# A change to a kernel

A Trainium2 kernel in Tile for eight cores. Each change is traced through the code before it is run; then its result is given, and at the end why.

## The inputs

From the reference program:

~~~python
kernel_name = 'mk_adaln_d1_jaxref_r8_2bd802'
~~~

The reference program's inputs, by name, type and shape, before any split over the cores:

~~~text
L0_attn_x: bfloat16 [8, 512, 128]
L0_attn_Wqkv: bfloat16 [384, 128]
L0_attn_bqkv: bfloat16 [384]
L0_attn_Wout: bfloat16 [128, 128]
L0_attn_bout: bfloat16 [128]
L0_attn_gamma: bfloat16 [128]
L0_attn_beta: bfloat16 [128]
L0_ffn_ln1_w: bfloat16 [128]
L0_ffn_ln1_b: bfloat16 [128]
L0_ffn_w_qkv: bfloat16 [128, 384]
L0_ffn_w_proj: bfloat16 [128, 128]
L0_ffn_ln2_w: bfloat16 [128]
L0_ffn_ln2_b: bfloat16 [128]
L0_ffn_gate_w: bfloat16 [128, 8]
L0_ffn_gate_b: bfloat16 [8]
L0_ffn_w1: bfloat16 [8, 128, 512]
L0_ffn_w2: bfloat16 [8, 512, 128]
L0_c: bfloat16 [8, 128]
L0_wmod: bfloat16 [128, 768]
~~~

## The kernel

This version passes the check below. Parts that the changes do not touch are left out, as marked.

~~~python
import random
import numpy as np
import concourse.bass as bass
import concourse.tile as tile
from concourse import mybir
F32 = mybir.dt.float32
BF = mybir.dt.bfloat16
FH = mybir.dt.float16
U32 = mybir.dt.uint32
A = mybir.AluOpType
AF = mybir.ActivationFunctionType
PSUM = bass.MemoryType.PSUM
P = 128
NT = 4
H = 16
HE = 8
# ... lines 17 to 30 stand in the diff
    def __getitem__(self, k):
        return self.t[k]
class Clock:
    def __init__(self, warm):
        self.ticks, self.warm = {}, warm
    def stream(self, t, dur, cols, fixed=False):
        rem, ticks, warm = dur, self.ticks, self.warm
        while True:
            k = int((t + TICK0) / TICK)
            f = 1.0 if fixed or ticks.get(k - 1, 0) < warm else 0.615 if ticks.get(k - 2, 0) >= warm else 0.5
            can = ((k + 1) * TICK - TICK0 - t) / f
            if can >= rem:
                ticks[k] = ticks.get(k, 0) + cols * rem / dur
                return t + rem * f
            ticks[k] = ticks.get(k, 0) + cols * can / dur
            rem -= can
            t = (k + 1) * TICK - TICK0 + 1e-6
class Sched:
# ... lines 49 to 59 stand in the diff
        lastw, readers, users = {}, {}, {}
        for o in ops:
            pred = set()
            for k in o["r"]:
                pred.update(lastw.get(k, ()))
                readers.setdefault(k, []).append(o["i"])
# ... lines 66 to 75 left out
            for k in o["ps"]:
                users.setdefault(k, []).append(o["i"])
            o["new"] = [k for k in o["w"] if isinstance(k, PTile) and users[k] == [o["i"]]]
            o["pred"] = pred
            o["t0"] = max([self.avail.get(k, 0.0) for k in o["r"] if isinstance(k, str)] + [0.0])
        self.users = users
        self.nuse = {k: len(v) for k, v in users.items()}
        self.succ = [[] for _ in ops]
# ... lines 84 to 90 stand in the diff
            self.cpl[i] = o["dur"] + max([self.cpl[j] + self.lat(i, j) for j in self.succ[i]] + [0.0])
    def choose(self, on):
# ... lines 93 to 104 stand in the diff
        rt = [o["t0"] for o in ops]
        ready = {e: [] for e in ("pe", "act", "dve", "pool", "dma")}
        for o in ops:
            if not o["pred"]:
                ready[E[o["i"]]].append(o["i"])
        free = dict.fromkeys(ready, 0.0)
        slots = {p: [0.0] * n for p, (_, n) in self.pools.items()}
        where, start, order = {}, [0.0] * len(ops), []
        left = dict(self.nuse)
        end = 0.0
        clk = Clock(warm)
        todo = len(ops)
        while todo:
            todo -= 1
            best = None
            for e, lst in ready.items():
# ... lines 121 to 132 left out
                te = max(free[e], min(cand)[0])
# ... lines 134 to 137 left out
            if best is None:
                return 1e9, None, None, None
            te, _, i = best
            o = ops[i]
            for k in o["new"]:
                where[k] = min((x, n) for n, x in enumerate(slots[k.pool]) if x is not None)[1]
                slots[k.pool][where[k]] = None
# ... lines 145 to 151 stand in the diff
            ready[E[i]].remove(i)
            order.append(i)
            for k in o["ps"]:
                left[k] -= 1
                if left[k] == 0:
                    slots[k.pool][where[k]] = fin + 0.1
# ... lines 158 to 163 left out
    def replay(self, order, where, warm, pe=1.0):
        ops, clk = self.ops, Clock(warm)
        rt = [o["t0"] for o in ops]
        free = dict.fromkeys(("pe", "act", "dve", "pool", "dma"), 0.0)
        slots = {}
        left = dict(self.nuse)
        for i in order:
            o = ops[i]
            e = self.E[i]
# ... lines 173 to 179 stand in the diff
                if left[k] == 0:
                    slots[k.pool, where[k]] = fin + 0.15
            for j in self.succ[i]:
                rt[j] = max(rt[j], fin + self.lat(i, j))
        return max(free.values())
    def cost(self, extra=None):
# ... lines 186 to 193 stand in the diff
        movable = [o["i"] for o in self.ops if o["alt"]]
# ... lines 195 to 204 stand in the diff
                    new[i] += rnd.gauss(0, 6)
            elif kind < 0.75:
                a = rnd.randrange(n)
                d = rnd.gauss(0, 5)
                for i in range(a, min(n, a + rnd.randrange(2, 40))):
                    new[i] += d
            else:
                t, e, d = rnd.randrange(NT), rnd.choice(("pe", "act", "dve", "pool")), rnd.gauss(0, 3)
                for o in self.ops:
                    if o["tile"] == t and o["eng"] == e:
                        new[o["i"]] += d
            v = self.cost(new)
            if v <= best:
                best, ex, on = v, new, non
        self.choose(on)
        return best, ex
    def run(self, rounds=0):
        self.prepare()
        _, ex = self.search(rounds) if rounds else (0, None)
        end, order, where, start = self.plan(ex)
        ops, users = self.ops, self.users
        for i in order:
            o = ops[i]
            o["start"] = start[i]
            for k in o["new"]:
                k.t = self.pools[k.pool][0].tile(k.shape, k.dt, name=f"{k.pool}{where[k]}")
            o["alt_on"] = self.on[i]
            (o["alt"][2] if self.on[i] else o["fn"])()
        self.end = end
# ... lines 234 to 245 left out
def _consts():
    ident = np.eye(P, dtype=np.float32)
    causal = np.triu(np.ones((64, 64), np.float32))
    causal = np.concatenate([causal, causal], axis=0)
# ... lines 250 to 252 left out
    code = np.concatenate([ident * (e + 1) - 1 for e in range(NE)], axis=1)
    iota8 = np.tile(np.arange(NE, dtype=np.float32), (P, 1))
    sel = np.zeros((NR, NR, P), np.float32)
    for r in range(NR):
        sel[r, r] = 1
# ... lines 258 to 268 left out
def kernel(tc, ins, outs):
    nc = tc.nc
    out = outs[0]
    I = {k[3:]: v for k, v in ins.items()}
    x, c = I["attn_x"], I["c"]
    tabs = [nc.inline_tensor(t, name=n) for t, n in zip(_consts(), ("t_id", "t_sel", "t_mask", "t_code"))]
    from contextlib import ExitStack
    with ExitStack() as st:
        cp = st.enter_context(tc.tile_pool(name="cp", bufs=1))
        wk = st.enter_context(tc.tile_pool(name="wk", bufs=NT))
        sp = st.enter_context(tc.tile_pool(name="sp", bufs=1, space=PSUM))
        mp = st.enter_context(tc.tile_pool(name="mp", bufs=1, space=PSUM))
        sch = Sched({"m": (mp, 4), "s": (sp, 2)})
        op, ptile = sch.op, sch.ptile
        def load(shape, dt, name, src, eng=nc.sync):
            t = cp.tile(shape, dt, name=name)
            eng.dma_start(out=t[:], in_=src)
            return t
        def row(v, r=1):
            return v[:].rearrange("(r d) -> r d", r=r)
        def col(v):
            return v.rearrange("(p o) -> p o", o=1)
        veca = cp.tile([len(ROWS_A), P], BF, name="veca")
        vecc = cp.tile([len(ROWS_C), P], BF, name="vecc")
        nc.gpsimd.memset(veca[:], 1.0)
        vecb = cp.tile([len(ROWS_B), P], BF, name="vecb")
        nc.gpsimd.memset(vecb[:], 0.0)
        xt = load([P, NT, P], BF, "xt", x[0].rearrange("(t p) d -> p t d", p=P))
        ccol = load([P, 1], BF, "ccol", col(c[0]), nc.scalar)
        wmod = load([P, 6 * P], BF, "wmod", I["wmod"][:], nc.scalar)
        ident_t = load([P, P], FH, "ident", tabs[0][:])
# ... lines 300 to 308 stand in the diff
        nc.sync.dma_start(out=lncol[:, 0:1], in_=col(I["ffn_ln1_w"]))
        nc.sync.dma_start(out=lncol[:, 1:2], in_=col(I["ffn_ln1_b"]))
        w2qkv = load([P, 3 * P], BF, "w2qkv", I["ffn_w_qkv"][:])
        wproj = load([P, P], BF, "wproj", I["ffn_w_proj"][:])
        nc.sync.dma_start(out=vecb[0:1, :], in_=row(I["ffn_ln2_w"]))
        nc.sync.dma_start(out=vecb[1:2, :], in_=row(I["ffn_ln2_b"]))
        nc.sync.dma_start(out=vecb[2:3, 0:NE], in_=row(I["ffn_gate_b"]))
        gw = load([P, NE], BF, "gw", I["ffn_gate_w"][:])
        codes = load([P, NE + NE * P], FH, "codes", tabs[3][:])
        w1 = load([P, NE, 512], BF, "w1", I["ffn_w1"].rearrange("e d h -> d e h"))
        w2 = cp.tile([P, 4, NE, P], BF, name="w2")
# ... lines 320 to 326 stand in the diff
        ident = ident_t[:]
        def sel(r, n=P):
            k = next(len(rows) for rows in (ROWS_A, ROWS_B, ROWS_C) if r in rows)
            return sel_t[0:k, RI[r] * P:RI[r] * P + n]
        seq = sel_t[:, NR * P + P:]
        causal = masks[:, 0:64]
        hmd = masks[:, 64:64 + 512].rearrange("p (j t) -> p j t", j=4)
        bd = masks[:, 576:576 + 144]
        iota8 = codes[:, 0:NE]
        code = codes[:, NE:NE + NE * P]
        nhalf = cp.tile([P, 4], F32, name="nhalf")
        nc.gpsimd.memset(nhalf[:], -0.5)
        V, G, S, T = nc.vector, nc.gpsimd, nc.scalar, nc.tensor
# ... lines 340 to 343 left out
        scb = cp.tile([P, P], FH, name="scb")
        lncf = cp.tile([P, 2], F32, name="lncf")
        mb = cp.tile([P, 4, P], F32, name="mb")
        gg = cp.tile([P, 2, P], F32, name="gg")
        sg = cp.tile([P, 2, P], F32, name="sg")
        gam = cp.tile([P, P], F32, name="gam")
# ... lines 350 to 362 stand in the diff
            op("dve", 0.07, lambda: V.scalar_tensor_tensor(out=sc[:], in0=th[:], scalar=1.0, in1=ccol[:], op0=A.add, op1=A.mult), ["th", "ccol"], ["sc"])
            wp = ptile("m", [P, 3, P])
            def f():
                for j in range(3):
                    T.matmul(wp[:, j, :], wq_n[:, j, :], ident, start=(j == 0), stop=(j == 2))
            op("pe", 0.6, f, ["wq_n", "ident"], [wp])
            op("act", 0.37, lambda: S.copy(wT[:], wp[:]), [wp], ["wT"], alt=("dve", 0.46, lambda: V.tensor_copy(out=wT[:], in_=wp[:])))
            mo_ = ptile("m", [P, 2])
            def f():
                for j in range(2):
                    T.matmul(mo_[:, j:j + 1], wmod[:, j * P:(j + 1) * P], sc[:], start=(j == 0), stop=(j == 1))
            op("pe", 0.2, f, ["wmod", "sc"], [mo_])
            def f():
                V.tensor_scalar(out=mods[:, 0:1], in0=mo_[:, 0:1], scalar1=0.5, scalar2=None, op0=A.mult)
                V.tensor_scalar(out=mods[:, 1:2], in0=mo_[:, 1:2], scalar1=0.5, scalar2=1.0, op0=A.mult, op1=A.add)
# ... lines 378 to 381 left out
            op("act", 0.48, lambda: S.activation(mb[:], mbp[:], AF.Copy, scale=0.5), [mbp], ["mb"])
            def clamp(k, src):
                nm = f"g{k}"
                op("pool", 0.6, lambda: G.tensor_scalar(out=sg[:, k, :], in0=src, scalar1=0.0, scalar2=2.0, op0=A.is_ge, op1=A.mult), ["mb"], ["s" + nm], alt=("dve", 0.2, lambda: V.tensor_scalar(out=sg[:, k, :], in0=src, scalar1=0.0, scalar2=2.0, op0=A.is_ge, op1=A.mult)))
                op("pool", 0.26, lambda: G.tensor_scalar(out=sg[:, k, :], in0=sg[:, k, :], scalar1=-1.0, scalar2=1.0, op0=A.add, op1=A.mult), ["s" + nm], ["s" + nm], alt=("dve", 0.13, lambda: V.tensor_scalar(out=sg[:, k, :], in0=sg[:, k, :], scalar1=-1.0, scalar2=1.0, op0=A.add, op1=A.mult)))
                op("pool", 0.4, lambda: G.tensor_tensor(out=gg[:, k, :], in0=sg[:, k, :], in1=src, op=A.mult), ["s" + nm, "mb"], [nm], alt=("dve", 0.2, lambda: V.tensor_tensor(out=gg[:, k, :], in0=sg[:, k, :], in1=src, op=A.mult)))
# ... lines 388 to 414 stand in the diff
                if i == 0:
                    op("pool", 0.26, lambda: G.tensor_scalar(out=cb1[:], in0=mb[:, 2, :], scalar1=1.0, scalar2=1.0, op0=A.add, op1=A.mult), ["mb"], ["cb1"])
                    op("pool", 0.13, lambda: G.tensor_copy(out=lncf[:], in_=lncol[:]), ["lncol"], ["lncf"])
            vbp = ptile("m", [P, 2, P])
            def f():
                for k, r in enumerate(("ln2w", "ln2b")):
                    T.matmul(vbp[:, k, :], sel(r), vecb[:], start=(k == 0), stop=(k == 1))
# ... lines 422 to 424 left out
        def rstd(tag, src_keys, stat, scale=None, eps=1e-5, sch=sch):
# ... lines 426 to 434 left out
        def ln_stats(tag, keys, src, sch=sch):
# ... lines 436 to 442 left out
        hT = cp.tile([P, NT, P], FH, name="hT")
        qk = cp.tile([P, NT, 2, P], FH, name="qk")
        vones = cp.tile([P, NT, H, 9], FH, name="vones")
        nc.gpsimd.memset(vones[:, :, :, 8:9], 1.0)
        v2 = cp.tile([P, NT, H, 9], FH, name="v2")
        nc.gpsimd.memset(v2[:, :, :, 8:9], 1.0)
# ... lines 449 to 455 stand in the diff
        fin = cp.tile([P, NT, P], BF, name="fin")
        every = cp.tile([P, NT, 8, P], BF, name="every")
        def stage_a(i):
            sch.tile = i
            n = str(i)
            mu, mk, rs, rk = ln_stats("x", ["xt"], lambda: xt[:, i, :])
            xh = wk.tile([P, P], FH, name="xh")
# ... lines 463 to 467 left out
            def f():
                T.matmul(qkp[:, 0:2, :], veca[:], seq, start=True, stop=False)
                T.matmul(qkp[:, 2, :], sel("bv"), veca[:], start=False, stop=False)
            op("pe", 0.37, f, ["veca", "sel", "xh" + n], [qkp], cols=18)
            def f():
                for j in range(2):
                    T.matmul(qkp[:, j, :], wT[:, j, :], hT[:, i, :], start=False, stop=False)
                T.matmul(qkp[:, 2, :], hT[:, i, :], wT[:, 2, :], start=False, stop=True)
# ... lines 476 to 486 left out
            am = wk.tile([P, 4, 4, 64], BF, name="am", bufs=3)
            for half in range(2):
                sps = ptile("s", [P, 2, 8, 64])
                def f(half=half, sps=sps):
                    for s in range(2):
                        for j in range(4):
                            for g2 in range(2):
                                g = 2 * half + g2
# ... lines 495 to 503 stand in the diff
                for t in range(i):
                    T.matmul(kv[:], ktok[:, t, :], vones[:, t].rearrange("p h f -> p (h f)")[:, None, :].to_broadcast([P, 2, 144]), start=(t == 0), stop=False)
                T.matmul(kv[:, 1, :], ktok[0:64, i, :], vones[0:64, i].rearrange("p h f -> p (h f)"), start=(i == 0), stop=True)
            op("pe", 0.23 + 0.3 * i, f, [f"ktok{t}" for t in range(i + 1)] + [f"vones{t}" for t in range(i + 1)], [kv])
            kvs = wk.tile([P, 2, 144], BF, name="kvs")
            op("dve", 0.369 if i else 0.22, lambda: V.tensor_tensor(out=kvs[:, ss[0]:2, :], in0=kv[:, ss[0]:2, :], in1=bd[:, None, :].to_broadcast([P, len(ss), 144]), op=A.mult),
               [kv, "masks"], ["kvs" + n])
            av = ptile("m", [P, H, 9])
            for half in range(2):
                def f(half=half):
                    avf = av[:].rearrange("p h f -> p (h f)")
                    if half == 0:
                        for s in ss:
                            T.matmul(avf[64 * s:64 * s + 64], qk[:, i, 0, 64 * s:64 * s + 64], kvs[:, s, :], start=True, stop=False)
                    for s in range(2):
                        r = slice(64 * s, 64 * s + 64)
                        for h in range(8 * half, 8 * half + 8):
                            T.matmul(av[r, h, :], am[r, h // 4, h % 4, :], vones[r, i, h, :], start=(half == 0 and h == 0 and s not in ss), stop=(h == H - 1))
# ... lines 522 to 526 left out
            op("dve", 0.202, lambda: V.tensor_tensor(out=ao[:], in0=av[:, :, 0:8], in1=den[:, :, None].to_broadcast([P, H, HE]), op=A.mult), [av, "dena" + n], ["aoa" + n])
            aTp = ptile("m", [P, P], FH)
            aT = wk.tile([P, P], FH, name="aTa")
            op("pe", 0.15, lambda: T.transpose(aTp[:], ao[:].rearrange("p h f -> p (h f)"), ident), ["aoa" + n], [aTp], cols=128)
            op("act", 0.158, lambda: S.copy(aT[:], aTp[:]), [aTp], ["aTa" + n], alt=("dve", 0.2, lambda: V.tensor_copy(out=aT[:], in_=aTp[:])))
            ops_ = ptile("m", [P, 2, P])
# ... lines 533 to 539 stand in the diff
            rs1, rk1 = rstd("o", ["ssq" + n], ssq[:], scale=1.0 / P)
            op("dve", 0.263, lambda: V.scalar_tensor_tensor(out=x1[:, i, :], in0=ops_[:, 1, :], scalar=rs1, in1=xb[:, i, :], op0=A.mult, op1=A.add), [ops_, rk1, "xb" + n], ["x1" + n])
            mu2, mk2, rs2, rk2 = ln_stats("1", ["x1" + n], lambda: x1[:, i, :])
            t2 = wk.tile([P, P], F32, name="t2")
            op("dve", 0.263, lambda: V.scalar_tensor_tensor(out=t2[:], in0=x1[:, i, :], scalar=mu2, in1=cb1[:], op0=A.subtract, op1=A.mult), ["x1" + n, mk2, "cb1"], ["t2" + n])
            op("dve", 0.263, lambda: V.scalar_tensor_tensor(out=h2h[:, i, :], in0=t2[:], scalar=rs2, in1=mb[:, 1, :], op0=A.mult, op1=A.add), ["t2" + n, rk2, "mb"], ["h2h" + n])
# ... lines 546 to 549 left out
            xnT = wk.tile([P, P], FH, name="xnT")
            op("pe", 0.15, lambda: T.transpose(hhT[:], hh[:], ident), ["hh" + n], [hhT], cols=128)
            op("act", 0.344, lambda: S.activation(xnT[:], hhT[:], AF.Identity, scale=lncf[:, 0:1], bias=lncf[:, 1:2]), [hhT, "lncf"], ["xnT" + n], alt=("dve", 0.325, lambda: V.tensor_scalar(out=xnT[:], in0=hhT[:], scalar1=lncf[:, 0:1], scalar2=lncf[:, 1:2], op0=A.mult, op1=A.add)))
            qp = ptile("m", [P, 3, P])
            def f():
                T.matmul(qp[:, 1, :], w2qkv[:, P:2 * P], xnT[:], start=True, stop=False)
                T.matmul(qp[:, 0, :], w2qkv[:, 0:P], xnT[:], start=False, stop=False)
# ... lines 557 to 568 stand in the diff
            sch.tile = qt
# ... lines 570 to 580 stand in the diff
        def stage_b(i, cc, sch, native, redo=False):
            op, ptile = sch.op, sch.ptile
            sch.tile = i
            n = str(i)
            acc = ptile("m", [P, H, 9])
            for part in [range(k, k + 1) for k in range(NT)]:
# ... lines 587 to 593 stand in the diff
            op("dve", 0.165, lambda: V.reciprocal(out=den[:], in_=acc[:, :, 8]), [acc], ["denb" + n])
            op("dve", 0.202, lambda: V.tensor_tensor(out=ao[:], in0=acc[:, :, 0:8], in1=den[:, :, None].to_broadcast([P, H, HE]), op=A.mult), [acc, "denb" + n], ["aob" + n])
            if not redo:
                lim = wk.tile([P, H], F32, name="lim")
                op("pool", 0.16, lambda: G.tensor_scalar(out=lim[:], in0=den[:], scalar1=1.0 / DEN_MAX, scalar2=1.0, op0=A.is_ge, op1=A.mult), ["denb" + n], ["lim" + n])
                op("pool", 0.16, lambda: G.tensor_scalar(out=good[:, i, :], in0=den[:], scalar1=1.0 / DEN_MIN, scalar2=1.0, op0=A.is_le, op1=A.mult), ["denb" + n], ["good" + n])
                op("pool", 0.2, lambda: G.tensor_tensor(out=good[:, i, :], in0=good[:, i, :], in1=lim[:], op=A.mult), ["lim" + n, "good" + n], ["good" + n])
# ... lines 601 to 605 left out
            def f():
                T.matmul(h3[:], ident, h2h[:, i, :], start=True, stop=False)
                T.matmul(h3[:], aT[:], wproj[:], start=False, stop=True)
# ... lines 609 to 617 left out
            op("dve", 0.198, lambda: V.tensor_copy(out=xT[:], in_=xTp[:]), [xTp], ["xT3" + n], alt=("act", 0.158, lambda: S.copy(xT[:], xTp[:])))
            lg = ptile("m", [P, NE])
            def f():
                T.matmul(lg[:], sel("gate_b"), vecb[:, 0:NE], start=True, stop=False)
                T.matmul(lg[:], xT[:], gw[:], start=False, stop=True)
            op("pe", 0.25, f, ["xT3" + n, "vecb", "sel"], [lg], cols=8)
            mx = wk.tile([P, 8], F32, name="mx")
# ... lines 625 to 631 stand in the diff
            for hf in range(2):
                xmp = ptile("m", [P, 4, P])
                op("pe", 0.43, lambda hf=hf, xmp=xmp: T.matmul(xmp[:], xn[:], dg[:, 4 * hf:4 * hf + 4, :], start=True, stop=True), ["xn" + n, "dg" + n], [xmp], cols=512)
                if hf == 0:
                    op("dve", 0.602, lambda xmp=xmp: V.tensor_copy(out=xm[:, 0:4, :], in_=xmp[:]), [xmp], [f"xm{n}0"], alt=("act", 0.478, lambda xmp=xmp: S.copy(xm[:, 0:4, :], xmp[:])))
                else:
                    op("act", 0.478, lambda xmp=xmp: S.copy(xm[:, 4:8, :], xmp[:]), [xmp], [f"xm{n}1"], alt=("dve", 0.602, lambda xmp=xmp: V.tensor_copy(out=xm[:, 4:8, :], in_=xmp[:])))
# ... lines 639 to 641 left out
                def f(ch=ch):
                    for e in range(NE):
                        T.matmul(hp[:, ch, :], w1[:, e, ch * P:(ch + 1) * P], xm[:, e, :], start=(ch == 0 and e == 0), stop=(ch == 3 and e == NE - 1))
                op("pe", 0.86, f, [f"xm{n}0", f"xm{n}1", "w1"], [hp], cols=1024)
            g = wk.tile([P, 4, P], BF, name="g")
            if native:
                op("act", 0.478, lambda: S.activation(g[:], hp[:], AF.Gelu_apprx_tanh), [hp, "exp", "tanh"], ["g" + n])
            else:
                sq = wk.tile([P, 4, P], F32, name="sq", bufs=1)
                op("act", 0.478, lambda: S.activation(sq[:], hp[:], AF.Square), [hp], ["sq" + n])
# ... lines 652 to 658 stand in the diff
                for c2 in range(2):
                    def f(hf=hf, yq=yq, c2=c2):
                        for ch in range(2 * c2, 2 * c2 + 2):
                            T.matmul(yq[:], g[:, ch, :], w2[:, ch, 4 * hf:4 * hf + 4, :], start=(ch == 0), stop=(ch == 3))
                    op("pe", 0.855, f, ["g" + n, "w2"], [yq], cols=1024)
                def masked(hf=hf, yq=yq):
# ... lines 665 to 670 left out
            def f():
                T.matmul(mo[:], aT[:], wproj[:], start=True, stop=False)
                T.matmul(mo[:], ident, h2h[:, i, :], start=False, stop=False)
                for e in range(NE):
                    plain = ymop[e // 4]["alt_on"] == (e < 4)
                    T.matmul(mo[:], dg[:, e, :] if plain else ident, ym[:, e, :], start=False, stop=(e == NE - 1))
# ... lines 677 to 682 left out
            def f():
                cc.remote_dma_broadcast_einops(every[:, i], fin[:, i, :], remote_sem=cc.sems[i], repeat="R p f -> S p R f")
                cc.wait_inc(cc.sems[i], 16, acquire=[every[:, i]])
                nc.sync.dma_start(out=out[:, i * P:(i + 1) * P, :].rearrange("r p d -> p r d"), in_=every[:, i])
# ... lines 687 to 694 left out
        def verdict(cc):
            def f():
                with nc.allow_low_precision(reason="small counts"):
                    V.tensor_reduce(out=good1[:], in_=good[:].rearrange("p t h -> p (t h)"), axis=mybir.AxisListType.X, op=A.add)
            op("dve", 0.15, f, [f"good{i}" for i in range(NT)], ["good1"])
            def f():
                cc.remote_dma_broadcast_einops(good8[:], good1[:], remote_sem=cc.sems[NT], repeat="R p f -> S p R f")
                cc.wait_inc(cc.sems[NT], 16, acquire=[good8[:]])
            op("pool", 0.3, f, ["good1"], ["good8"])
            bp = ptile("m", [P, 8])
            op("pe", 0.2, lambda: T.matmul(bp[:], onesp[:], good8[:].rearrange("p r o -> p (r o)"), start=True, stop=True), ["good8"], [bp])
            op("dve", 0.1, lambda: V.tensor_reduce(out=goodi[:], in_=bp[:], axis=mybir.AxisListType.X, op=A.min), [bp], ["goodi"])
        def exact(i):
            for h in range(H):
                g, j = h // 4, h % 4
# ... lines 710 to 716 stand in the diff
                V.tensor_scalar(out=nm[:], in0=mx[:], scalar1=-8 ** -0.5, scalar2=None, op0=A.mult)
                pe_ = wk.tile([P, NT, P], BF, name="prow", bufs=2)
                S.activation(pe_[:].rearrange("p a b -> p (a b)"), sv, AF.Exp, bias=nm[:], scale=8 ** -0.5)
# ... lines 720 to 730 stand in the diff
            for i in range(NT):
# ... lines 732 to 738 stand in the diff
                    again = Sched(sch.pools)
                    exact(i)
                    stage_b(i, cc, again, False, redo=True)
                    again.emit()
                cc.remote_dma_broadcast_einops(whole[:], fin[:].rearrange("p t f -> p (t f)"), remote_sem=cc.sems[NT + 1], repeat="R p x -> S p R x")
# ... lines 744 to 746 left out
~~~

## The check

Each version is built for the chip and then run in the instruction-level simulator with its race detector on. The run must end, and the outputs must be finite and agree with the reference within bounds. A version can fail by a data race, a semaphore race, a deadlock, NaN or inf, wrong values, a read of memory that it has not written, or a refusal by the build. The simulator fills memory that was never written with NaN and refuses most reads of bytes that still belong to an earlier tile. Tile gives a tile its slot at its first write; tiles of one tag take their slots in the order in which the code first writes them, while other ready work may be reordered; a deadlock over slots is found when the kernel is built.

## Change 1, to the kernel above

~~~diff
--- before.py
+++ after.py
@@ -17,14 +17,15 @@
 NE = 8
 ROWS_A = ["bq", "bk", "bv", "one", "eps", "eps2"]
 ROWS_B = ["ln2w", "ln2b", "gate_b"]
-ROWS_C = ["bout", "gamma", "beta"]
+ROWS_C = ["gamma", "beta"]
 RI = {n: i for rows in (ROWS_A, ROWS_B, ROWS_C) for i, n in enumerate(rows)}
 NR = len(ROWS_A)
 EPS = 1e-4 * 8 ** 0.5
 SHIFT = 72.0
 DEN_MIN, DEN_MAX = 1e-31, 1e31
-TILE_BIAS = 2.5
-TICK, TICK0, WARM = 3.4133, 1.6, 3500
+BIAS_A, TILE_BIAS = 2.5, 5
+LATE = 0
+TICK, TICK0, WARM = 3.4133, 1.6, 3250
 class PTile:
     def __init__(self, pool, shape, dt):
         self.pool, self.shape, self.dt, self.t = pool, shape, dt, None
@@ -49,11 +50,11 @@
     JOINT = ("exp", "tanh")
     OUT = {"pe": 0.2, "act": 0.19, "dve": 0.14, "pool": 0.09, "dma": 1.3}
     def __init__(self, pools):
-        self.pools, self.ops, self.avail, self.tile = pools, [], {}, 0
+        self.pools, self.ops, self.avail, self.tile, self.first = pools, [], {}, 0, True
     def ptile(self, pool, shape, dt=F32):
         return PTile(pool, shape, dt)
     def op(self, eng, dur, fn, r=(), w=(), cols=0, fixed=False, alt=None):
-        self.ops.append(dict(eng=eng, dur=dur, fn=fn, r=list(r), w=list(w), tile=self.tile, i=len(self.ops), cols=cols, fixed=fixed, alt=alt, alt_on=False))
+        self.ops.append(dict(eng=eng, dur=dur, fn=fn, r=list(r), w=list(w), tile=self.tile, i=len(self.ops), cols=cols, fixed=fixed, alt=alt, alt_on=False, late=False, first=self.first, link=None))
         return self.ops[-1]
     def prepare(self):
         ops = self.ops
@@ -84,7 +85,7 @@
         for o in ops:
             for p in o["pred"]:
                 self.succ[p].append(o["i"])
-        self.choose([False] * len(ops))
+        self.choose([bool(o["alt"]) and len(o["alt"]) > 3 and o["late"] for o in ops])
         self.cpl = [0.0] * len(ops)
         for o in reversed(ops):
             i = o["i"]
@@ -93,12 +94,13 @@
         self.on = on
         self.E = [o["alt"][0] if c else o["eng"] for o, c in zip(self.ops, on)]
         self.D = [o["alt"][1] if c else o["dur"] for o, c in zip(self.ops, on)]
+        self.C = [o["alt"][3] if c and len(o["alt"]) > 3 else o["cols"] for o, c in zip(self.ops, on)]
     def lat(self, i, j):
         a, b = self.E[i], self.E[j]
         return (1.1 if b == "dma" else 0.0) + (self.OUT[a] if a != b or a == "dve" else 0.0)
     def plan(self, extra=None, warm=WARM):
         ops, E, D, lat = self.ops, self.E, self.D, self.lat
-        prio = [self.cpl[o["i"]] - TILE_BIAS * o["tile"] for o in ops]
+        prio = [self.cpl[o["i"]] - (BIAS_A if o["first"] else TILE_BIAS) * o["tile"] for o in ops]
         if extra:
             prio = [p + e for p, e in zip(prio, extra)]
         npred = [len(o["pred"]) for o in ops]
@@ -145,7 +147,7 @@
             start[i] = te
             fin = te + D[i]
             if E[i] == "pe":
-                fin = clk.stream(te, D[i], o["cols"], o["fixed"])
+                fin = clk.stream(te, D[i], self.C[i], o["fixed"])
             o["rdur"] = fin - te
             end = max(end, fin)
             free[E[i]] = fin
@@ -173,7 +175,7 @@
             te = max(free[e], rt[i])
             for k in o["new"]:
                 te = max(te, slots.get((k.pool, where[k]), 0.0))
-            fin = clk.stream(te, o["dur"] * pe, o["cols"], o["fixed"]) if e == "pe" else te + self.D[i]
+            fin = clk.stream(te, self.D[i] * pe, self.C[i], o["fixed"]) if e == "pe" else te + self.D[i]
             free[e] = fin
             for k in o["ps"]:
                 left[k] -= 1
@@ -186,8 +188,8 @@
         end, order, where, _ = self.plan(extra)
         if order is None:
             return end
-        return 0.5 * (self.replay(order, where, 3300) + self.replay(order, where, 4500, 1.04)) + 0.1 * end
-    def search(self, rounds, seed=2):
+        return 0.5 * (self.replay(order, where, 3200) + self.replay(order, where, 3500, 1.02)) + 0.1 * end
+    def search(self, rounds, seed=1):
         rnd = random.Random(seed)
         n = len(self.ops)
         best, ex, on = self.cost(), [0.0] * n, self.on
@@ -195,10 +197,12 @@
         for _ in range(rounds):
             new, non = list(ex), on
             kind = rnd.random()
-            if rnd.random() < 0.3:
+            if movable and rnd.random() < 0.3:
                 non = list(on)
                 for i in rnd.sample(movable, rnd.randrange(1, 3)):
-                    non[i] = not non[i]
+                    for k in (i, self.ops[i]["link"]):
+                        if k is not None:
+                            non[k] = not non[k]
             self.choose(non)
             if kind < 0.4:
                 for i in rnd.sample(range(n), 3):
@@ -300,9 +304,9 @@
         wq_n = load([P, 3, P], BF, "wq_n", I["attn_Wqkv"].rearrange("(j p) d -> p j d", p=P))
         nc.sync.dma_start(out=veca[0:3, :], in_=row(I["attn_bqkv"], 3))
         sel_t = load([NR, NR * P + P + 2 * P], FH, "sel_t", tabs[1][:])
-        nc.sync.dma_start(out=vecc[0:1, :], in_=row(I["attn_bout"]))
-        nc.sync.dma_start(out=vecc[1:2, :], in_=row(I["attn_gamma"]))
-        nc.sync.dma_start(out=vecc[2:3, :], in_=row(I["attn_beta"]))
+        nc.sync.dma_start(out=vecc[0:1, :], in_=row(I["attn_gamma"]))
+        nc.sync.dma_start(out=vecc[1:2, :], in_=row(I["attn_beta"]))
+        bocol = load([P, 1], BF, "bocol", col(I["attn_bout"]))
         wo_n = load([P, P], BF, "wo_n", I["attn_Wout"][:])
         masks = load([P, P * 4 + 64 + 144], FH, "masks", tabs[2][:])
         lncol = cp.tile([P, 2], BF, name="lncol")
@@ -320,7 +324,7 @@
         for cc_ in range(4):
             nc.sync.dma_start(out=w2[:, cc_], in_=I["ffn_w2"][:, cc_ * P:(cc_ + 1) * P, :].rearrange("e p d -> p e d"))
         sch.avail.update({"xt": 2.9, "ccol": 3.3, "wmod": 4.5, "ident": 3.4, "wq_n": 4.3, "veca": 5.2, "sel": 5.6, "vecc": 6.6,
-                          "wo_n": 7.0, "masks": 7.6, "lncol": 8.5, "w2qkv": 9.0, "wproj": 9.5, "vecb": 11.0, "codes": 12.0,
+                          "bocol": 6.8, "wo_n": 7.0, "masks": 7.6, "lncol": 8.5, "w2qkv": 9.0, "wproj": 9.5, "vecb": 11.0, "codes": 12.0,
                           "w1": 16.0, "w2": 20.0})
         onesp = cp.tile([P, P], FH, name="onesp")
         nc.gpsimd.memset(onesp[:], 1.0)
@@ -350,13 +354,12 @@
         gbe = cp.tile([P, P], F32, name="gbe")
         cb1 = cp.tile([P, P], F32, name="cb1")
         xb = cp.tile([P, NT, P], F32, name="xb")
-        va = cp.tile([P, 3, P], F32, name="va")
+        va = cp.tile([P, 2, P], F32, name="va")
         vb = cp.tile([P, 2, P], F32, name="vb")
         wof = cp.tile([P, P], F32, name="wof")
         wo2 = cp.tile([P, 2, P], FH, name="wo2")
-        wsum = cp.tile([P, 2], F32, name="wsum")
+        cen = cp.tile([P, P], FH, name="cen")
         bof = cp.tile([1, P], F32, name="bof")
-        bsum = cp.tile([1, 2], F32, name="bsum")
         bo2 = cp.tile([1, 2, P], FH, name="bo2")
         def setup():
             op("act", 0.1, lambda: S.activation(th[:], ccol[:], AF.Tanh, scale=0.5), ["ccol"], ["th"])
@@ -388,27 +391,26 @@
                 op("pool", 0.49, lambda: G.tensor_scalar(out=gg[:, k, :], in0=gg[:, k, :], scalar1=0.25, scalar2=None, op0=A.max), [nm], [nm], alt=("dve", 0.13, lambda: V.tensor_scalar(out=gg[:, k, :], in0=gg[:, k, :], scalar1=0.25, scalar2=None, op0=A.max)))
                 op("pool", 0.4, lambda: G.tensor_tensor(out=gg[:, k, :], in0=sg[:, k, :], in1=gg[:, k, :], op=A.mult), ["s" + nm, nm], [nm], alt=("dve", 0.2, lambda: V.tensor_tensor(out=gg[:, k, :], in0=sg[:, k, :], in1=gg[:, k, :], op=A.mult)))
             clamp(0, mb[:, 0, :])
-            vap = ptile("m", [P, 3, P])
-            def f():
-                for k, r in enumerate(("gamma", "beta", "bout")):
-                    T.matmul(vap[:, k, :], sel(r), vecc[:], start=(k == 0), stop=(k == 2))
-            op("pe", 0.6, f, ["vecc", "sel"], [vap])
-            op("act", 0.37, lambda: S.copy(va[:], vap[:]), [vap], ["va"], alt=("dve", 0.46, lambda: V.tensor_copy(out=va[:], in_=vap[:])))
+            vap = ptile("m", [P, 2, P])
+            def f():
+                for k, r in enumerate(("gamma", "beta")):
+                    T.matmul(vap[:, k, :], sel(r), vecc[:], start=(k == 0), stop=(k == 1))
+            op("pe", 0.4, f, ["vecc", "sel"], [vap])
+            op("act", 0.27, lambda: S.copy(va[:], vap[:]), [vap], ["va"], alt=("dve", 0.33, lambda: V.tensor_copy(out=va[:], in_=vap[:])))
             op("pool", 0.41, lambda: G.tensor_tensor(out=gam[:], in0=gg[:, 0, :], in1=va[:, 0, :], op=A.mult), ["g0", "va"], ["gam"], alt=("dve", 0.2, lambda: V.tensor_tensor(out=gam[:], in0=gg[:, 0, :], in1=va[:, 0, :], op=A.mult)))
-            wop = ptile("m", [P, P])
-            op("pe", 0.22, lambda: T.matmul(wop[:], wo_n[:], ident, start=True, stop=True), ["wo_n", "ident"], [wop])
-            def f():
-                V.tensor_reduce(out=wsum[:, 0:1], in_=wop[:], axis=mybir.AxisListType.X, op=A.add)
-                V.tensor_reduce(out=bsum[:, 0:1], in_=va[0:1, 2, :], axis=mybir.AxisListType.X, op=A.add)
-                V.tensor_scalar(out=wsum[:, 1:2], in0=wsum[:, 0:1], scalar1=1.0 / P, scalar2=None, op0=A.mult)
-                V.tensor_scalar(out=bsum[:, 1:2], in0=bsum[:, 0:1], scalar1=1.0 / P, scalar2=None, op0=A.mult)
-                V.tensor_scalar(out=wof[:], in0=wop[:], scalar1=wsum[:, 1:2], scalar2=None, op0=A.subtract)
-                V.tensor_scalar(out=bof[:], in0=va[0:1, 2, :], scalar1=bsum[:, 1:2], scalar2=None, op0=A.subtract)
-            op("dve", 1.05, f, [wop, "va"], ["wof"])
-            op("pool", 0.23, lambda: G.tensor_copy(out=wo2[:, 0, :], in_=wof[:]), ["wof"], ["wo2"])
-            op("pool", 0.41, lambda: G.tensor_tensor(out=wo2[:, 1, :], in0=wof[:], in1=gam[:], op=A.mult), ["wof", "gam"], ["wo2"])
-            op("pool", 0.23, lambda: G.tensor_copy(out=bo2[:, 0, :], in_=bof[:]), ["wof"], ["wo2"])
-            op("pool", 0.41, lambda: G.tensor_tensor(out=bo2[:, 1, :], in0=bof[:], in1=gam[0:1, :], op=A.mult), ["wof", "gam"], ["wo2"])
+            op("pool", 0.26, lambda: G.tensor_scalar(out=cen[:], in0=ident, scalar1=-1.0 / P, scalar2=None, op0=A.add), ["ident"], ["cen"],
+               alt=("dve", 0.13, lambda: V.tensor_scalar(out=cen[:], in0=ident, scalar1=-1.0 / P, scalar2=None, op0=A.add)))
+            wop = ptile("m", [P, 2, P])
+            def f():
+                T.matmul(wop[:, 0, :], wo_n[:], cen[:], start=True, stop=True)
+                T.matmul(wop[0:1, 1, :], bocol[:], cen[:], start=True, stop=True)
+            op("pe", 0.4, f, ["wo_n", "cen", "bocol"], [wop])
+            op("act", 0.158, lambda: S.copy(wof[:], wop[:, 0, :]), [wop], ["wof"], alt=("dve", 0.2, lambda: V.tensor_copy(out=wof[:], in_=wop[:, 0, :])))
+            op("act", 0.158, lambda: S.copy(bof[:], wop[0:1, 1, :]), [wop], ["bof"], alt=("dve", 0.2, lambda: V.tensor_copy(out=bof[:], in_=wop[0:1, 1, :])))
+            op("act", 0.158, lambda: S.copy(wo2[:, 0, :], wop[:, 0, :]), [wop], ["wo2"], alt=("dve", 0.2, lambda: V.tensor_copy(out=wo2[:, 0, :], in_=wop[:, 0, :])))
+            op("act", 0.158, lambda: S.copy(bo2[:, 0, :], wop[0:1, 1, :]), [wop], ["bo2"], alt=("dve", 0.2, lambda: V.tensor_copy(out=bo2[:, 0, :], in_=wop[0:1, 1, :])))
+            op("pool", 0.41, lambda: G.tensor_tensor(out=wo2[:, 1, :], in0=wof[:], in1=gam[:], op=A.mult), ["wof", "gam"], ["wo2g"], alt=("dve", 0.2, lambda: V.tensor_tensor(out=wo2[:, 1, :], in0=wof[:], in1=gam[:], op=A.mult)))
+            op("pool", 0.41, lambda: G.tensor_tensor(out=bo2[:, 1, :], in0=bof[:], in1=gam[0:1, :], op=A.mult), ["bof", "gam"], ["bo2g"], alt=("dve", 0.2, lambda: V.tensor_tensor(out=bo2[:, 1, :], in0=bof[:], in1=gam[0:1, :], op=A.mult)))
             op("pool", 0.41, lambda: G.tensor_tensor(out=gbe[:], in0=gg[:, 0, :], in1=va[:, 1, :], op=A.mult), ["g0", "va"], ["gbe"])
             for i in range(NT):
                 op("pool", 0.38, lambda i=i: G.tensor_tensor(out=xb[:, i, :], in0=xt[:, i, :], in1=gbe[:], op=A.add), ["xt", "gbe"], [f"xb{i}"], alt=("dve", 0.2, lambda i=i: V.tensor_tensor(out=xb[:, i, :], in0=xt[:, i, :], in1=gbe[:], op=A.add)))
@@ -449,7 +451,8 @@
         ktok = cp.tile([P, NT, P], FH, name="ktok")
         x1 = cp.tile([P, NT, P], F32, name="x1")
         h2h = cp.tile([P, NT, P], FH, name="h2h")
-        q2 = cp.tile([P, NT, P], FH, name="q2")
+        q2 = cp.tile([P, NT, 4, P], FH, name="q2")
+        nc.vector.memset(q2[:].rearrange("p n g q -> p (n g q)"), 0.0)
         k2m = cp.tile([P, NT, 4, P], FH, name="k2m")
         kr = cp.tile([P, 2], F32, name="kr")
         pt = cp.tile([P, NT, NT, H, P], BF, name="pt")
@@ -495,9 +498,14 @@
                                 T.matmul(sps[64 * s:64 * s + 64, g2, j, :], km[32 * g:32 * g + 32, j, 64 * s:64 * s + 64],
                                          qk[32 * g:32 * g + 32, i, 0, 64 * s:64 * s + 64], start=True, stop=True)
                 op("pe", 0.3, f, ["km" + n, "qk" + n], [sps], cols=256)
-                op("dve", 0.602, lambda half=half, sps=sps: V.tensor_tensor(
-                    out=am[:, 2 * half:2 * half + 2], in0=sps[:, :, 0:4, :],
-                    in1=causal[:, None, None, :].to_broadcast([P, 2, 4, 64]), op=A.mult), [sps, "masks"], [f"am{n}{half}"])
+                cm = causal[:, None, None, :].to_broadcast([P, 2, 4, 64])
+                amh = am[:, 2 * half:2 * half + 2]
+                direct = ("dve", 0.602, lambda sps=sps, cm=cm, amh=amh: V.tensor_tensor(out=amh, in0=sps[:, :, 0:4, :], in1=cm, op=A.mult))
+                copied = ("act", 0.478, lambda sps=sps, amh=amh: S.copy(amh, sps[:, :, 0:4, :]))
+                masked = ("dve", 0.335, lambda cm=cm, amh=amh: V.tensor_tensor(out=amh, in0=amh, in1=cm, op=A.mult))
+                o1 = op(*copied, [sps, "masks"], [f"am{n}{half}"], alt=direct)
+                o2 = op(*masked, [f"am{n}{half}"], [f"am{n}{half}"], alt=("dve", 0.0, lambda: None))
+                o1["link"], o2["link"] = o2["i"], o1["i"]
             ss = [1] if i == 0 else [0, 1]
             kv = ptile("m", [P, 2, 144])
             def f():
@@ -533,7 +541,7 @@
             def f():
                 T.matmul(ops_[:], sel_t[0:1, NR * P:NR * P + P], bo2[:], start=True, stop=False)
                 T.matmul(ops_[:], aT[:], wo2[:], start=False, stop=True)
-            op("pe", 0.62, f, ["aTa" + n, "wo2", "sel"], [ops_], cols=256)
+            op("pe", 0.62, f, ["aTa" + n, "wo2", "wo2g", "bo2", "bo2g", "sel"], [ops_], cols=256)
             jk = wk.tile([P, P], FH, name="jk")
             ssq = wk.tile([P, 1], F32, name="ssq")
             op("act", 0.251, lambda: S.activation(jk[:], ops_[:, 0, :], AF.Square, accum_out=ssq[:]), [ops_], ["ssq" + n])
@@ -557,12 +565,13 @@
                 T.matmul(qp[:, 2, :], xnT[:], w2qkv[:, 2 * P:3 * P], start=False, stop=True)
             op("pe", 0.45, f, ["xnT" + n, "w2qkv"], [qp], cols=384)
             if i == 0:
-                ksum = wk.tile([P, 1], F32, name="ksum", bufs=1)
-                op("dve", 0.198, lambda: V.tensor_reduce(out=ksum[:], in_=qp[:, 1, :], axis=mybir.AxisListType.X, op=A.add), [qp], ["ksum"])
-                op("dve", 0.07, lambda: V.tensor_scalar(out=kr[:, 0:1], in0=ksum[:], scalar1=-1.0 / P, scalar2=None, op0=A.mult), ["ksum"], ["kr"])
+                kj = wk.tile([P, P], FH, name="kj", bufs=1)
+                op("act", 0.25, lambda: S.activation(kj[:], qp[:, 1, :], AF.Identity, scale=-1.0 / P, accum_out=kr[:, 0:1]), [qp], ["kr"])
             kc = wk.tile([P, P], FH, name="kc")
             op("dve", 0.258, lambda: V.tensor_scalar(out=kc[:], in0=qp[:, 1, :], scalar1=kr[:, 0:1], scalar2=None, op0=A.add), [qp, "kr"], ["kc" + n], alt=("act", 0.252, lambda: S.activation(kc[:], qp[:, 1, :], AF.Identity, bias=kr[:, 0:1])))
-            op("act", 0.158, lambda: S.copy(q2[:, i, :], qp[:, 0, :]), [qp], ["q2" + n], alt=("dve", 0.2, lambda: V.tensor_copy(out=q2[:, i, :], in_=qp[:, 0, :])))
+            for g in range(4):
+                r = slice(32 * g, 32 * g + 32)
+                op("act", 0.158, lambda r=r, g=g: S.copy(q2[r, i, g, :], qp[r, 0, :]), [qp], [f"q2{n}{g}"], alt=("dve", 0.2, lambda r=r, g=g: V.tensor_copy(out=q2[r, i, g, :], in_=qp[r, 0, :])))
             op("dve", 0.335, lambda: V.tensor_tensor(out=k2m[:, i], in0=kc[:, None, :].to_broadcast([P, 4, P]), in1=hmd, op=A.mult), ["kc" + n, "masks"], ["k2m" + n])
             op("act", 0.158, lambda: S.copy(v2[:, i, :, 0:8], qp[:, 2, :].rearrange("p (h f) -> p h f", h=H)), [qp], ["v2" + n], alt=("dve", 0.2, lambda: V.tensor_copy(out=v2[:, i, :, 0:8], in_=qp[:, 2, :].rearrange("p (h f) -> p h f", h=H))))
         def block(kt, qt):
@@ -570,11 +579,14 @@
             for half in range(2):
                 sps = ptile("s", [P, 2, 4, P])
                 def f(half=half, sps=sps):
-                    for j in range(4):
-                        for g2 in range(2):
-                            g = half * 2 + g2
-                            T.matmul(sps[:, g2, j, :], k2m[32 * g:32 * g + 32, kt, j, :], q2[32 * g:32 * g + 32, qt, :], start=True, stop=True)
-                op("pe", 0.52, f, [f"k2m{kt}", f"q2{qt}"], [sps], cols=256)
+                    for j in range(2):
+                        T.matmul(sps[:, j], k2m[:, kt, 2 * half + j, :], q2[:, qt], start=True, stop=True)
+                def f2(half=half, sps=sps):
+                    for k in range(8):
+                        j, g = k % 2, (k // 2 + 2 * (k % 2)) % 4
+                        T.matmul(sps[:, j, g, :], k2m[32 * g:32 * g + 32, kt, 2 * half + j, :], q2[32 * g:32 * g + 32, qt, g, :], start=True, stop=True)
+                op("pe", 0.88, f, [f"k2m{kt}"] + [f"q2{qt}{g}" for g in range(4)], [sps], cols=1024, alt=("pe", 0.52, f2, 256))
+                sch.ops[-1]["late"] = max(kt, qt) >= LATE
                 op("act", 0.904, lambda half=half, sps=sps: S.activation(
                     pt[:, qt, kt, 8 * half:8 * half + 8, :], sps[:].rearrange("p a b q -> p (a b) q"), AF.Exp, bias=-SHIFT, scale=8 ** -0.5),
                     [sps], [f"pt{qt}{kt}{half}", "exp"])
@@ -587,7 +599,7 @@
                 def f(part=part):
                     for kt in part:
                         for h in range(H):
-                            T.matmul(acc[:, h, :], pt[:, i, kt, h, :], v2[:, kt, h, :], start=(kt == 0 and h == 0), stop=(kt == NT - 1 and h == H - 1))
+                            T.matmul(acc[:, h, :], pt[:, i, kt, 4 * (h % 4) + h // 4, :], v2[:, kt, h, :], start=(kt == 0 and h == 0), stop=(kt == NT - 1 and h == H - 1))
                 op("pe", 0.465 * len(part), f, [f"pt{n}{kt}{hf}" for kt in part for hf in range(2)] + [f"v2{kt}" for kt in part], [acc], cols=144 * len(part), fixed=True)
             den = wk.tile([P, H], F32, name="denb")
             ao = wk.tile([P, H, HE], FH, name="aob")
@@ -625,7 +637,7 @@
             ix = wk.tile([P, 8], U32, name="ix")
             oh = wk.tile([P, NE], F32, name="oh")
             dg = wk.tile([P, NE, P], FH, name="dg")
-            xm = wk.tile([P, NE, P], FH, name="xm")
+            xm = wk.tile([P, NE, P], FH, name="xm", bufs=3)
             op("dve", 0.13, lambda: V.max(out=mx[:], in_=lg[:]), [lg], ["mx" + n])
             op("dve", 0.13, lambda: V.max_index(out=ix[:], in_max=mx[:], in_values=lg[:]), [lg, "mx" + n], ["ix" + n])
             op("dve", 0.39, lambda: V.tensor_scalar(out=dg[:].rearrange("p e t -> p (e t)"), in0=code, scalar1=ix[:, 0:1], scalar2=None, op0=A.is_equal), ["ix" + n, "codes"], ["dg" + n])
@@ -652,7 +664,7 @@
                 op("dve", 0.6, lambda: V.scalar_tensor_tensor(out=sq[:], in0=sq[:], scalar=1.0 / 0.044715, in1=hp[:], op0=A.add, op1=A.mult), ["sq" + n, hp], ["sq" + n])
                 op("act", 0.52, lambda: S.activation(sq[:], sq[:], AF.Tanh, scale=0.044715 * 0.7978845608028654), ["sq" + n], ["sq" + n, "tanh"])
                 op("dve", 0.6, lambda: V.scalar_tensor_tensor(out=g[:], in0=sq[:], scalar=1.0, in1=hp[:], op0=A.add, op1=A.mult), ["sq" + n, hp], ["g" + n])
-            ym = wk.tile([P, NE, P], BF, name="ym")
+            ym = wk.tile([P, NE, P], BF, name="ym", bufs=3)
             ymop = []
             for hf in range(2):
                 yq = ptile("m", [P, 4, P])
@@ -710,7 +722,7 @@
                 sps = sp.tile([P, 2, 8, 64], F32, name=f"s{h % 2}")
                 sv = sps[:, 0].rearrange("p a b -> p (a b)")
                 for kt in range(NT):
-                    T.matmul(sv[:, kt * P:(kt + 1) * P], q2[32 * g:32 * g + 32, i, :], k2m[32 * g:32 * g + 32, kt, j, :], start=(kt == 0), stop=(kt == NT - 1))
+                    T.matmul(sv[:, kt * P:(kt + 1) * P], q2[32 * g:32 * g + 32, i, g, :], k2m[32 * g:32 * g + 32, kt, j, :], start=(kt == 0), stop=(kt == NT - 1))
                 mx = wk.tile([P, 1], F32, name="rowmax")
                 V.tensor_reduce(out=mx[:], in_=sv, axis=mybir.AxisListType.X, op=A.max)
                 nm = wk.tile([P, 1], F32, name="rowneg")
@@ -720,11 +732,12 @@
                 tp = mp.tile([P, NT, P], F32, name=f"m{h % 2}")
                 for kt in range(NT):
                     T.matmul(tp[:, kt, :], pe_[:, kt, :], ident, start=(kt == 0), stop=(kt == NT - 1))
-                V.tensor_copy(out=pt[:, i, :, h, :], in_=tp[:])
+                V.tensor_copy(out=pt[:, i, :, 4 * j + g, :], in_=tp[:])
         with tc.collective(replica_groups=[list(range(8))], shared_outs=[every[:], good8[:], whole[:]], sems=NT + 2) as cc:
             setup()
             for i in range(NT):
                 stage_a(i)
+            sch.first = False
             for n in range(NT):
                 for kt, qt in [(k, n) for k in range(n + 1)] + [(n, q) for q in range(n)]:
                     block(kt, qt)
@@ -732,7 +745,7 @@
                 stage_b(i, cc, sch, i >= 1)
             verdict(cc)
             with tc.manual_schedule():
-                sch.run(6000)
+                sch.run(5000)
             safe = nc.values_load(goodi[0:1, 0:1], min_val=0, max_val=P * NT * H)
             with tc.If(safe < P * NT * H):
                 for i in range(NT):
~~~

### Trace

1. The diff, hunk by hunk.
- Constants: `ROWS_C` drops bout; biases, `LATE = 0` and `WARM` change.
- `Sched`: new `late`, `first`, `link`; column counts from `self.C`; initial choice, costs and search differ.
- Loads: `vecc` shrinks to two rows; new `bocol` [128,1].
- `va` becomes [P,2,P]; `cen` replaces the two sum tiles.
- Setup: centring moves from DVE reductions into two matmuls into `wop` [P,2,P].
- `q2` becomes [P,NT,4,P], zeroed, with four copies per tile.
- `am` gets copy-then-mask with a linked alternative.
- `kr` comes from an ACT accumulator.
- `block`: full-array matmuls, with alternative `f2` in row tiles; heads of `pt` are permuted.
- `xm` and `ym` get `bufs=3`.
- `exact` follows the new indices; `sch.first = False`; 5000 rounds.

2. Vectors. `sel("gamma")` finds k = 2 and reads `sel_t[0:2, 0:128]`; beta reads columns 128 to 255. `vecc` rows 0 and 1 are written by two DMAs. `va[:, 0]` is gamma and `va[:, 1]` beta, as `gam` and `gbe` use them. No printed reader takes `va[:, 2]` any longer. Closed.

3. Centring. `cen` is the identity minus 1/128; both 127/128 and -1/128 are exact in fp16. `T.matmul(wop[:, 0, :], wo_n[:], cen[:])` gives the transposed weight minus its mean over outputs, which equals the old `wof`. `bocol` as a 128×1 stationary gives one row at partition 0: the centred bias. Does the second `start=True` harm the first result? The Trainium skill's PSUM page says that only bits are cleared, not data, and nothing accumulates here. The bank takes 1 KiB. `bo2`, `bo2g`, `wo2` and `wo2g` are all in the reader's list. Pool reads only SBUF (`ident`, `wof`, `bof`, `gam`). Closed.

4. `am`. With the alternative off, ACT writes bf16 from `sps[:, :, 0:4, :]` and DVE multiplies in place; both halves share the key `am{n}{half}`, so the order is write, then mask. With it on, DVE masks directly and the second operation is empty. `link` flips both together, so a half-masked state needs both members sampled in one round. If `rnd.sample` picks both, each flips twice and returns to its start, still consistent. Closed.

5. `kr`. Identity with scale -1/128, accumulated over 128 keys in fp32, is minus the mean, the same number that the two removed DVE lines made. `kj` is never read. Tile orders `kr` before `kc`. Closed.

6. `q2`. The memset covers 4×4×128 elements per partition before any copy. Copy g writes partitions 32g to 32g+31 of block g, so the tile is block-diagonal in g. The off-diagonal zeros are written bytes. For the full-array form, `k2m[:, kt, J, :]` holds head J of each group, and the rhs has 4×128 columns, so `sps[:, j]` holds 512 fp32, one bank. Column block g is the head with group g and index J: h = 4g + J.

7. `pt` indices. The exponential flattens (j, g), so the stored index is 8·half + 4j + g = 4J + g. `stage_b` reads `4 * (h % 4) + h // 4` = 4J + g. For h = 0 that is 0; h = 6 (g 1, J 2) gives 9; h = 15 gives 15. `exact` writes `4 * j + g`, with `q2[..., i, g, :]` on the right rows. Closed.

8. `bufs=3` for `xm` and `ym`. Tile 3 takes the slot of an earlier tile, likely tile 0's. Could tile 3's first write be emitted before tile 0's last read? `Sched` does not model these slots; the priority term puts the tiles' priorities, not their times, 5 µs apart each, 15 µs between 0 and 3, against a chain of a few µs. A possible deadlock, but not likely. Space: `q2` adds 3 KiB while the two tags free 4 KiB; no growth of note.

9. Which form of `block` runs? `sch.ops[-1]["late"] = max(kt, qt) >= LATE` is true for every block, since LATE is 0. `prepare` then chooses the alternative for operations with four-element alternatives, so the search starts with `f2` on in all 16 × 2 places. It flips a few at a time and keeps only improvements; `f2` costs 0.52 against 0.88. Most halves are thus expected to run `f2`.

10. `f2` by hand, j = k % 2, g = (k // 2 + 2·(k % 2)) % 4:
- k=0: bank 0, rows 0–31.
- k=1: bank 1, rows 64–95.
- k=2: bank 0, rows 32–63.
- k=3: bank 1, rows 96–127.
- k=4: bank 0, rows 64–95; k=5: bank 1, rows 0–31; k=7: bank 1, rows 32–63.
Bank 0 receives row tiles 0, 1, 2, 3, each writing all 128 partitions. The old loop wrote `sps[:, g2, j, :]` with g = half·2 + g2, so each bank had exactly one row tile; `stage_a` still pads its tile to [P,2,8,64] for that effect.

11. Does anything order k=0 before k=2? Both are TensorE instructions with no wait between them. The Trainium skill's TensorE page says that matmuls in distinct row groups run concurrently, starting about 4 ns apart; 128 columns stream for about 53 ns warm. One matmul in another bank between them does not separate them. Its PSUM page says different row tiles may not write one bank at the same time, that software must synchronise them, and that at four or more columns the collision error is raised. Tile gives queue order only between two TensorE instructions, which does not cover row tiles.

12. Does completion in program order close it? No: the collision concerns writes in flight in the same cycles, not which finishes last. The alternation may be meant to spread the banks, but with four row groups in flight it pairs two per bank.

13. Weighing. Values, indices and new operands close. The slot cut is a remote risk. The row-tile writes of `f2` into one bank occur in the form the schedule starts from, so the forecast is a PSUM bank conflict, with some doubt about whether the detector treats alternated matmuls as overlapping.

Verdict before the run: it fails with a data race (chance of passing: 36 in 100).

### Result

The version failed with a data race.

~~~text
concourse.bass_interp.WorkerRaceCondition: Worker process crashed during simulation: 1 (exit code 1), 2 (exit code 1), 3 (exit code 1), 4 (exit code 1), 5 (exit code 1), 6 (exit code 1), 7 (exit code 1), 8 (exit code 1)
Worker 1 raised bass_rust.PsumBankConflict: PSUM bank conflict (core 0): PE WRITE(s1_936) and the earlier PE WRITE(s1_936) both use PSUM bank 2, partitions 0-31, and nothing orders them: the earlier instruction is PE instruction #666 and engine PE is only synchronized with PE instructions through #650. PSUM collision: two Tensor Engine matmuls from different row tiles (stationary operands at SBUF partitions 0 and 32, tiling mode 32x128) write the same PSUM bank quadrant (partitions 0-127 and 0-127) without ordering. The PE array runs different row tiles of one tiling mode concurrently; on trn2 [cut]
Prior Instruction I-937 :  PE Matmult out=[dt.float32@s1_936_set:[[1024, 128], [1, 128]]] in=[dt.float16@q2_186_set:[[2048, 32], [1, 128]], dt.float16@k2m_188_set+256:[[2048, 32], [1, 128]]] start_tensor_calc=True stop_tensor_calc=True tile_size=(32, 128) tile_position=(0, 0) ldweights=False  layer=timed_kernel
Current Instruction I-939 :  PE Matmult out=[dt.float32@s1_936_set+128:[[1024, 128], [1, 128]]] in=[dt.float16@q2_186_set+65664:[[2048, 32], [1, 128]], dt.float16@k2m_188_set+65792:[[2048, 32], [1, 128]]] start_tensor_calc=True stop_tensor_calc=True tile_size=(32, 128) tile_position=(32, 0) ldweights=False  layer=timed_kernel
Prior Instruction Traceback:
File "kernel.py", line 748, in kernel
sch.run(5000)
File "kernel.py", line 236, in run
(o["alt"][2] if self.on[i] else o["fn"])()
File "kernel.py", line 587, in f2
T.matmul(sps[:, j, g, :], k2m[32 * g:32 * g + 32, kt, 2 * half + j, :], q2[32 * g:32 * g + 32, qt, g, :], start=True, stop=True)
E
~~~

## Trying a fix

Steps 9 to 11 found it: I-937 (PE instruction #666, rows 0, `g = 0`) and I-939 (rows 32, `g = 1`) are k=0 and k=2 of `f2` at half 0, both in bank 2. Four row tiles cannot share two banks; only the full-array `f` keeps this layout.

~~~diff
--- before.py
+++ after.py
@@ -582,10 +582,5 @@
                     for j in range(2):
                         T.matmul(sps[:, j], k2m[:, kt, 2 * half + j, :], q2[:, qt], start=True, stop=True)
-                def f2(half=half, sps=sps):
-                    for k in range(8):
-                        j, g = k % 2, (k // 2 + 2 * (k % 2)) % 4
-                        T.matmul(sps[:, j, g, :], k2m[32 * g:32 * g + 32, kt, 2 * half + j, :], q2[32 * g:32 * g + 32, qt, g, :], start=True, stop=True)
-                op("pe", 0.88, f, [f"k2m{kt}"] + [f"q2{qt}{g}" for g in range(4)], [sps], cols=1024, alt=("pe", 0.52, f2, 256))
-                sch.ops[-1]["late"] = max(kt, qt) >= LATE
+                op("pe", 0.88, f, [f"k2m{kt}"] + [f"q2{qt}{g}" for g in range(4)], [sps], cols=1024)
                 op("act", 0.904, lambda half=half, sps=sps: S.activation(
                     pt[:, qt, kt, 8 * half:8 * half + 8, :], sps[:].rearrange("p a b q -> p (a b) q"), AF.Exp, bias=-SHIFT, scale=8 ** -0.5),
~~~

Every block now issues two matmuls over all 128 rows, each filling one bank with 512 fp32, so no two row tiles meet there. Block-diagonal `q2` removes the other heads, and the `pt` indices already match 4J + g. The search now yields another order, so the three slots of `xm` and `ym` could still deadlock at build, and later faults may have been hidden by the crash. Both look less likely than a pass. Chance of passing: 83 in 100.

The patched version passed the check.

The pass confirms that dropping `f2` removes the collision, a cure, and that `xm` and `ym` build with `bufs=3`; the patched version was not run on a chip. It gives up the row-tiled alternative and leaves `LATE` unused. The cause's "at half 0" is false: `k2m` offset 256 is index 2, so half = 1. "Cannot share" and "only the full-array `f`" hold only without ordering: row tiles that wait for each other could keep this layout too. The forecast's "two matmuls" are per half, four per block. No other printed place needs mending.

## Why change 1 failed

The deciding rule is in the Trainium skill's PSUM page: different row tiles may not write one bank at the same time, and software must order them. Queue order does not. Before the change the old loop wrote `sps[:, g2, j, :]` with `g = half * 2 + g2`, which gave each bank a single row tile. A chip is harmed too: that page measured error 1004 at four or more columns, and these matmuls write 128.

The trace in hindsight. The forecast was right. Steps 10 and 11 decided it.

Step 4 is false in "both halves share the key": the key holds `half`, so each half has its own, and the two linked operations share it. Step 9 is false in "keeps only improvements": `if v <= best` also keeps equal costs.

Step 8's "chain of a few µs" is a guess. Its slot doubt about `xm` and `ym` is settled for the patched version, which keeps `bufs=3`. The result settles step 13's doubt: the detector does treat alternated matmuls as overlapping, and `f2` was emitted.

To carry over. When row-tiled matmuls are reordered or their output index changes, list for each PSUM bank the stationary start partitions that write it. Alternating banks does not order two row tiles that still share one.
